# A change to a kernel

A Trainium2 kernel in raw Bass. Each change is traced through the code before it is run; then its result is given, and at the end why.

## The inputs

From the reference program:

~~~python
kernel_name = 'mk_adaln_attn_ffn_d1_seqx_r4_a67d91'
~~~

The reference program's inputs, by name, type and shape:

~~~text
x: float32 [32, 64, 256]
fside_Bx8_0: float32 [32, 8]
condB_sharedgateprob: float32 [32]
itok_B_0_2: int32 [32]
L0_cond_Wg: float32 [8, 256, 1024]
L0_cond_Wu: float32 [8, 256, 1024]
L0_cond_Wd: float32 [8, 1024, 256]
L0_cond_Sg: float32 [256, 1024]
L0_cond_Su: float32 [256, 1024]
L0_cond_Sd: float32 [1024, 256]
L0_attn_W_qkv: float32 [256, 768]
L0_attn_b_qkv: float32 [768]
L0_attn_W_out: float32 [256, 256]
L0_attn_b_out: float32 [256]
L0_attn_w_sur: float32 [256]
L0_attn_b_sur: float32 []
L0_attn_threshold: float32 []
L0_cond2_wi: float32 [5, 256, 1024]
L0_cond2_wo: float32 [5, 1024, 256]
L0_cond2_swi: float32 [2, 256, 1024]
L0_cond2_swo: float32 [2, 1024, 256]
L0_cond2_g1: float32 [768, 256]
L0_cond2_g2: float32 [256, 3]
L0_ffn_ln1_w: float32 [256]
L0_ffn_ln1_b: float32 [256]
L0_ffn_ln2_w: float32 [256]
L0_ffn_ln2_b: float32 [256]
L0_ffn_conv_w: float32 [256, 1, 3]
L0_ffn_attn_w: float32 [256, 768]
L0_ffn_proj_w: float32 [256, 256]
L0_ffn_router_w: float32 [256, 4]
L0_ffn_expert_wv: float32 [4, 256, 2048]
L0_ffn_expert_proj: float32 [4, 1024, 256]
~~~

## The kernel

This version passes the check below. Parts that the changes do not touch are left out, as marked.

~~~python
import math
from contextlib import ExitStack
import numpy as np
import concourse.bass as bass
from concourse import mybir
F32 = mybir.dt.float32
F32R = mybir.dt.float32r
BF16 = mybir.dt.bfloat16
I32 = mybir.dt.int32
ALU = mybir.AluOpType
ACT = mybir.ActivationFunctionType
AX_X = mybir.AxisListType.X
P = 128
B, T, D = 32, 64, 256
N = B * T
KC = D // P
H, DH = 16, 16
F = 1024
FC = F // P
TW = 512
TT = N // TW
BT = TW // T
STEPS = TT * FC
NP = N // P
E_COND, E_TYPE, E_SHARED, E_MOE = 8, 5, 2, 4
SLOT = 256
HEAD = 2
LINE = 512
SLOTS = max((N + E_TYPE * (SLOT - T)) // SLOT, (N + E_MOE * (SLOT - 1)) // SLOT)
# ... lines 30 to 37 stand in the diff
    c[:, C_ID:C_ID + P] = np.eye(P)
    c[:, C_MEAN:C_MEAN + P] = 1.0 / D
    c[:, C_CAUSAL:C_CAUSAL + T] = np.where(np.arange(T)[None] <= (row % T)[:, None], 0.0, NEG)
    c[:, C_HEAD4:C_HEAD4 + H // 4] = (row % T // DH)[:, None] == np.arange(H // 4)[None]
    c[:, C_HALF:C_HALF + 2] = (row // T)[:, None] == np.arange(2)[None]
    inv = (1.0 / np.float32(10000.0) ** (np.arange(0, DH, 2, dtype=np.float32) / np.float32(DH))).astype(np.float32)
# ... lines 44 to 50 stand in the diff
    c[:, C_TWICE:C_TWICE + T] = (row % T)[:, None] == np.arange(T)[None]
    c[:, C_BLOCK:C_BLOCK + NP] = np.arange(NP) - NP
    c[:, C_PLACE] = row
    c[:, C_STEP:C_STEP + HALF_SLOTS + 1] = np.arange(HALF_SLOTS + 1) * (P / SLOT)
    c[:, C_WITHIN:C_WITHIN + P] = np.arange(P) / SLOT
    c[:, C_SPACE:C_SPACE + 2 * H] = np.repeat([-0.5, 0.5], H)
# ... lines 57 to 62 stand in the diff
def aligned(at):
    return (at + 31) // 32 * 32
def fill_line(nc, ctx, side=None):
    short = nc.sbuf_top % LINE if side else -aligned(nc.sbuf_base) % LINE
    if short:
        ctx.enter_context(nc.sbuf_tensor(f"fill_{aligned(nc.sbuf_base)}", [P, short // 4], F32, side=side))
class StageSemaphores:
    def __init__(self, nc, tag):
        self.nc, self.tag, self.held = nc, tag, []
    def __call__(self, name):
        self.held.append(self.nc.alloc_semaphore(name=f"{self.tag}_{name}"))
        return self.held[-1]
# ... lines 75 to 87 left out
class ExpertStage:
    def __init__(self, nc, ctx, tag, ups):
        self.up = ctx.enter_context(nc.sbuf_tensor(f"{tag}_stage_up", [P, ups, KC, F], F32))
# ... lines 91 to 115 left out
def paired_experts(nc, m, x, saved, stage, experts, hyp):
# ... lines 117 to 121 left out
    sem = StageSemaphores(nc, "cond")
# ... lines 123 to 127 left out
        sem(n) for n in ("t_made", "t_chain", "x_rounded", "x_lo_dve", "x_lo_pool", "zeroed"))
# ... lines 129 to 143 left out
    with ExitStack() as s:
        sb = lambda name, shape, dt=F32: s.enter_context(nc.sbuf_tensor(f"cond_{name}", shape, dt))
# ... lines 146 to 171 left out
        def sum_tasks(e, c, first, last, sums):
            if c < 2 and not first:
                sums(e, c + 2)
            elif c > 5 and not last:
                sums(e + 1, c - 6)
# ... lines 177 to 181 left out
        with nc.Block() as block:
            @block.sync
            def _(sp):
                sp.dma_start(m.const[:, 0:P], m.consts_dram[:, 0:P]).then_inc(ident_loaded, 16)
# ... lines 186 to 188 left out
                sp.dma_start(m.const[:, P:], m.consts_dram[:, P:]).then_inc(const_loaded, 16)
# ... lines 190 to 199 left out
                with sp.Fori(1, E - 1) as e:
                    load(e, experts(e))
                load(E - 1, experts(E - 1))
# ... lines 203 to 344 left out
            def _(act):
# ... lines 346 to 359 left out
                def sums(e, j):
# ... lines 361 to 630 left out
            def _(pool):
# ... lines 632 to 649 left out
                def sums(e, j):
# ... lines 651 to 696 left out
                def expert(e, first, last):
                    for c in range(CY):
                        raw_tasks(e, c, first, last, raws)
                        sum_tasks(e, c, first, last, sums)
# ... lines 701 to 787 left out
    sem = StageSemaphores(nc, tag)
# ... lines 789 to 797 left out
        sb = lambda name, shape, dt=F32: s.enter_context(nc.sbuf_tensor(f"{tag}_{name}", shape, dt))
# ... lines 799 to 1017 left out
class AttentionWeights:
    def __init__(self, nc, m, ctx, raw, tag, w_qkv, w_out, b_qkv=None, b_out=None, w_sur=None, side=None):
        sb = lambda name, shape, dt=F32: ctx.enter_context(nc.sbuf_tensor(f"{tag}_{name}", shape, dt, side=side))
# ... lines 1021 to 1026 left out
        if b_qkv is not None:
# ... lines 1028 to 1035 left out
            row = lambda name, n: sb(name, [P, n], F32R)
            self.vb_hi, self.vb_lo, self.vb_both, self.share = row("vb_hi", D), row("vb_lo", D), row("vb_both", D), row("share", P)
# ... lines 1038 to 1047 left out
    def round(self, act):
        act.wait_ge(self.loaded, 16 * len(self.loads))
        if self.biased:
            act.activation(self.share[:], self.m.const[:, C_ONE:C_ONE + 1].to_broadcast([P, P]), ACT.Copy, scale=2.0 / P)
# ... lines 1052 to 1060 left out
            sp.dma_start(dst, src, allow_slow_non_contiguous=True).then_inc(self.loaded, 16)
class Router:
    def __init__(self, nc, ctx, ln_w, ln_b, w_r, x_rows, table, sel):
        sb = lambda name, shape: ctx.enter_context(nc.sbuf_tensor(f"router_{name}", shape, F32))
        self.x_rows, self.table, self.sel = x_rows, table, sel
        self.w, self.b, self.wr = sb("w", [P, D]), sb("b", [P, D]), sb("wr", [P, KC, E_MOE])
        wide = lambda v: v.unsqueeze(0).to_broadcast([P, D])
        self.loads = [(self.w[:], wide(ln_w)), (self.b[:], wide(ln_b)), (self.wr[:], w_r.rearrange("(k p) e -> p k e", p=P))]
        self.loaded = ctx.enter_context(nc.semaphore("router_loaded"))
        fill_line(nc, ctx)
        self.res, self.x = sb("res", [P, 2, KC, P]), sb("x", [P, 2, D])
        self.stats, self.mean, self.rstd = sb("stats", [P, 2, 6]), sb("mean", [P, 2, 2]), sb("rstd", [P, 2])
# ... lines 1073 to 1097 stand in the diff
    return xT[:, c, both].rearrange("p (s t) -> p s t", t=T)[:, :, half]
def hyper_units(nc, m, tag, resT, qk, v_blk, space, spike, wo, bo, load_up, load_down):
    QK, GH, HP, VW, S = 2 * D, H // 4, H // 2, DH + 1, T // 2
    head4 = m.const[:, C_HEAD4:C_HEAD4 + GH]
    keys = (S, T)
    causal = [m.const[:, at:at + n].unsqueeze(1).to_broadcast([P, H, n]) for at, n in zip((C_FIRST, C_SECOND), keys)]
    lag = dict(turn=1, q_blk=1, k_blk=2, score=3, clamp=3, root_sq=3, root_ln=4, root=4, root_add=4, dist_ln=4,
               dist=5, mask=5, top=6, shift=5, prob=6, p_turn=7, p_take=7, mix=8, y=8, y_turn=8, y_take=9, out=9,
               add=9, stretch=1)
    order = dict(tensor='out mix score p_turn y_turn turn',
                 scalar='root_ln dist root p_take prob q_blk root_sq dist_ln',
                 vector='y_take k_blk add top stretch y clamp', gpsimd='mask root_add shift')
    last = max(lag.values())
    sem = StageSemaphores(nc, tag)
    stretched, turned, k_turned, q_taken, k_blocked = (
        sem(n) for n in ("stretched", "turned", "k_turned", "q_taken", "k_blocked"))
    scored, clamped, root_squared, root_logged, rooted = (
        sem(n) for n in ("scored", "clamped", "root_squared", "root_logged", "rooted"))
# ... lines 1116 to 1119 left out
    with ExitStack() as s2:
# ... lines 1121 to 1123 left out
        z, t, u = (sb2(n, [P, 2, H * T]) for n in ("z", "t", "u"))
        prob, pT = sb2("prob", [P, 2, H, T]), sb2("pT", [P, 2, HP, P])
        mx, rec = sb2("mx", [P, 2, H]), sb2("rec", [P, 2, H])
# ... lines 1127 to 1129 left out
        y_ps = m.bank[6][:, 0:H * VW]
        y_ps_h = y_ps.rearrange("p (h v) -> p h v", v=VW)
        yT_ps, o_ps = m.bank[7][:, 0:D], m.bank[7][:, D:2 * D]
        by_head = lambda a, q: a[:, 0:H * keys[q]].rearrange("p (h t) -> p h t", t=keys[q])
        halves = lambda a, q: a.rearrange("p a (h t) -> p a h t", t=keys[q])
        s_ps = [halves(m.ps[:, 2:4, 0:H // 2 * n], q) for q, n in enumerate(keys)]
        wide = lambda a, q: by_head(a[:, q], q)
# ... lines 1137 to 1139 left out
        def run(eng, name, phases):
            for it in range(NP + last):
                for ph in order[name].split():
                    if 0 <= it - lag[ph] < NP:
                        phases[ph](it - lag[ph], (it - lag[ph]) % 2)
        with nc.Block() as block:
# ... lines 1146 to 1151 left out
            def _(pe):
# ... lines 1153 to 1183 left out
                def mix(n, q):
                    pe.wait_ge(p_taken, n + 1)
                    wait(pe, y_scaled, n)
                    for hp in range(HP):
                        for sq in range(4):
                            row = slice(sq * S, (sq + 1) * S)
                            ins = pe.matmul(y_ps[row, hp * 2 * VW:(hp + 1) * 2 * VW], pT[:, q, hp, row],
# ... lines 1191 to 1221 left out
            def _(act):
                copy = lambda dst, src: act.activation(dst, src, ACT.Copy)
                def root_square(n, q):
                    act.wait_ge(clamped, n + 1)
                    wait(act, masked, n - 1)
                    act.activation(wide(t, q), wide(z, q), ACT.Square).then_inc(root_squared, 1)
                def root_log(n, q):
                    act.wait_ge(root_squared, n + 1)
                    act.activation(wide(t, q), wide(t, q), ACT.Ln, bias=m.minus_one[:]).then_inc(root_logged, 1)
                def root(n, q):
                    act.wait_ge(root_logged, n + 1)
                    act.activation(wide(t, q), wide(t, q), ACT.Exp, scale=0.5).then_inc(rooted, 1)
                def dist_log(n, q):
                    act.wait_ge(root_added, n + 1)
                    act.activation(wide(t, q), wide(z, q), ACT.Ln).then_inc(dist_logged, 1)
                def dist(n, q):
                    act.wait_ge(dist_logged, n + 1)
                    act.activation(wide(t, q), wide(t, q), ACT.Square, scale=0.5).then_inc(dist_done, 1)
                def exponential(n, q):
# ... lines 1241 to 1244 left out
                    act.activation(prob[:, q, :, 0:keys[q]], wide(u, q), ACT.Exp).then_inc(prob_done, 1)
# ... lines 1246 to 1253 left out
            def _(dve):
                def stretch(i, q):
                    wait(dve, turned, i - 1)
                    dve.tensor_tensor(x[:, q].rearrange("p (h d) -> p h d", d=DH), qk[:, i].rearrange("p (h d) -> p h d", d=DH),
                                      space[:, i].unsqueeze(2).to_broadcast([P, 2 * H, DH]), ALU.mult).then_inc(stretched, 1)
# ... lines 1259 to 1265 left out
                def clamp(n, q):
                    dve.wait_ge(scored, n + 1)
                    wait(dve, dist_logged, n - 1)
                    dve.tensor_scalar(halves(z[:, q, 0:H * keys[q]].rearrange("p (a n) -> p a n", a=2), q), s_ps[q], float(np.float32(1.0 + 1e-7)), None, ALU.max).then_inc(clamped, 1)
                def top(n, q):
                    dve.wait_ge(masked, n + 1)
                    wait(dve, shifted, n - 1)
                    dve.tensor_reduce(mx[:, q], wide(u, q), AX_X, ALU.max).then_inc(max_done, 1)
                def scale_y(n, q):
                    dve.wait_ge(mixed, n + 1)
                    wait(dve, y_scaled, n - 1)
                    dve.reciprocal(rec[:, q], y_ps_h[:, :, DH]).then_inc(rec_steps, 1)
                    dve.wait_ge(rec_steps, n + 1)
                    wait(dve, y_turned, n - 1)
                    dve.scalar_tensor_tensor(y[:, q].rearrange("p (h d) -> p h d", d=DH), y_ps_h[:, :, 0:DH], spike[:, n:n + 1],
                                             rec[:, q].unsqueeze(2).to_broadcast([P, H, DH]), ALU.mult, ALU.mult).then_inc(y_scaled, 1)
# ... lines 1282 to 1294 left out
            def _(pool):
                def root_add(n, q):
                    pool.wait_ge(rooted, n + 1)
                    pool.tensor_tensor(wide(z, q), wide(z, q), wide(t, q), ALU.add).then_inc(root_added, 1)
                def mask(n, q):
                    pool.wait_ge(dist_done, n + 1)
                    wait(pool, prob_done, n - 1)
                    pool.tensor_tensor(wide(u, q), causal[q], wide(t, q), ALU.subtract).then_inc(masked, 1)
                def shift(n, q):
                    pool.wait_ge(max_done, n + 1)
                    pool.tensor_tensor(wide(u, q), wide(u, q), mx[:, q].unsqueeze(2).to_broadcast([P, H, keys[q]]),
# ... lines 1306 to 1309 left out
def hyper_attention(nc, m, tag, srcT, resT, w, load_up, load_down):
    QK = 2 * D
    HP = H // 2
    VW = DH + 1
    SUB = TW // P
    half2 = m.const[:, C_HALF:C_HALF + 2]
    with ExitStack() as s:
        sb = lambda name, shape, dt=F32: s.enter_context(nc.sbuf_tensor(f"{tag}_{name}", shape, dt))
# ... lines 1318 to 1323 left out
        space = sb("space", [P, NP, 2 * H])
        sem = StageSemaphores(nc, tag + "_in")
# ... lines 1326 to 1332 left out
        with ExitStack() as s1:
# ... lines 1334 to 1340 left out
            r2, ln, root, inv, ep, en, sm, ser, below, cosh = (
                sb1(n, [P, NP, 2 * H]) for n in ("r2", "ln", "root", "inv", "ep", "en", "sm", "ser", "below", "cosh"))
            LINKS = 15
            qk_ps, v_ps = [m.bank[0], m.bank[1]], [m.bank[2][:, 0:D], m.bank[3][:, 0:D]]
            heads = lambda x: x.rearrange("p (h d) -> p h d", d=DH)
            with nc.Block() as block:
# ... lines 1347 to 1362 left out
                def _(pe):
                    pe.wait_ge(w.loaded, 16 * len(w.loads))
                    pe.wait_ge(w.ready, 1)
                    for i in range(NP):
# ... lines 1367 to 1369 left out
                        for ps, done, taken, cols in ((qk_ps, qk_done, qk_taken, slice(0, QK)),
# ... lines 1371 to 1374 left out
                            more = cols.start == QK
                            for k in range(KC):
                                for x, wx in ((src_hi, wq_hi), (src_hi, wq_lo), (src_lo, wq_hi)):
                                    ins = pe.matmul(ps[i % 2], x[:, q, k, t], wx[:, k, cols], start=(n == 0),
                                                    stop=(n == 3 * KC - 1 and not more))
                                    n += 1
                            if more:
# ... lines 1382 to 1385 left out
                    for i in range(NP):
                        for sq in range(4):
                            row, token = sq * T // 2, (i // 2 * 4 + sq) * T + i % 2 * T // 2
                            for k in range(KC):
                                ins = pe.matmul(m.bank[7][row:row + T // 2, i:i + 1], srcT[:, k, token:token + T // 2], ws[:, k:k + 1],
# ... lines 1391 to 1393 left out
                def _(act):
# ... lines 1395 to 1398 left out
                    def block_values(tt, h):
                        if h == 0:
                            act.wait_ge(v_doubled[tt % 2], 64 * (tt // 2 + (2 if tt == TT - 1 else 1)))
                        vo = v_blk[:, tt * SUB:(tt + 1) * SUB].rearrange("p i j g h v -> p (i j g) h v")[:, :, h, 0:DH]
                        vi = v_two[:, tt % 2].rearrange("p i j (g h d) -> p (i j g) h d", h=2, d=DH)[:, :, h]
# ... lines 1404 to 1420 left out
                    for rows, half in ((slice(0, P // 2), w.vb_hi), (slice(P // 2, P), w.vb_lo)):
                        act.activation(w.vb_both[rows], half[rows], ACT.Copy).then_inc(bias_joined, 1)
# ... lines 1423 to 1447 left out
                def _(dve):
# ... lines 1449 to 1463 left out
                    def space_norm(i):
                        dve.wait_ge(squared, i + 1)
                        x = heads(sq[:, i % 2])
                        dve.tensor_reduce(r2[:, i], x[:, :, 1:], AX_X, ALU.add).then_inc(made, 1)
                    def link(ins):
                        links[0] += 1
                        ins.then_inc(norm, 1)
                        dve.wait_ge(norm, links[0])
# ... lines 1472 to 1488 left out
                    def choose(at):
                        link(dve.scalar_tensor_tensor(ser[:, at], r2[:, at], 1.0, ser[:, at], ALU.is_lt, ALU.mult))
                        link(dve.tensor_tensor(ser[:, at], ser[:, at], sm[:, at], ALU.add))
                        link(dve.tensor_tensor(cosh[:, at], ep[:, at], en[:, at], ALU.add))
# ... lines 1493 to 1534 left out
def rotary(nc, m, srcT, src_at, resT, w, router, stored):
    tag = "rope"
    QK, GH = 2 * D, H // 4
# ... lines 1538 to 1546 left out
    order = dict(tensor="h_turn y_turn p_turn turn out mix route score",
# ... lines 1548 to 1552 left out
    sem = StageSemaphores(nc, tag)
# ... lines 1554 to 1565 left out
        sem(n) for n in ("x2_taken", "scaled", "weighed", "totalled", "lifted", "h_turned", "h_taken", "routed", "kept"))
    chosen, last_steps, last_lifted = sem("chosen"), sem("last_steps"), sem("last_lifted")
    with ExitStack() as s:
        sb = lambda name, shape, dt=F32: s.enter_context(nc.sbuf_tensor(f"{tag}_{name}", shape, dt))
# ... lines 1570 to 1587 left out
        heads = lambda a: a.rearrange("p (h d) -> p h d", d=DH)
# ... lines 1589 to 1592 left out
        y_ps = m.bank[6][:, 0:H * VW]
        y_ps_h = y_ps.rearrange("p (h v) -> p h v", v=VW)
        yT_ps, o_ps = m.bank[7][:, 0:D], m.bank[7][:, D:2 * D]
        hT_ps, lg_ps = m.bank[0][:, D:2 * D], m.bank[1][:, D:D + E_MOE]
        LATE = NP - (lag["keep"] - lag["aggr"]) - 1
        late_ps = m.bank[1][:, D + E_MOE:D + E_MOE * (NP - LATE + 1)]
# ... lines 1599 to 1607 left out
        def run(eng, name, phases, between=None):
            mine = order[name].split()
            def step(it, half, par):
                for ph in mine:
                    if not isinstance(it, int) or 0 <= it - lag[ph] < NP:
                        phases[ph](it - lag[ph], (par + lag[ph]) % 2, half + (par - lag[ph]) // 2)
# ... lines 1614 to 1618 left out
            with eng.Fori(first // 2, NP // 2) as half:
                for par in range(2):
                    step(half * 2 + par, half, par)
            for it in range(NP, NP + last):
                step(it, it // 2, it % 2)
        with nc.Block() as block:
            @block.sync
            def _(sp):
# ... lines 1627 to 1649 left out
                def bring_sum(i, q, nth):
                    wait(sp, out_done, i - 1)
                    sp.dma_start(router.res[:, q], resT[:, :, bass.ds(i * P, P)]).then_inc(sum_brought[q], 16)
                def bring_x(i, q, nth):
                    wait(sp, totalled, i - 1)
                    sp.dma_start(router.x[:, q], router.x_rows[bass.ds(i * P, P)]).then_inc(x_brought[q], 16)
                def store(i, q, nth):
                    sp.wait_ge(totalled, i + 1)
                    lifted_rows(sp, i)
                    sp.dma_start(router.table[bass.ds(i * P, P)], router.rows[:, q]).then_inc(stored[q], 16)
                router.load(sp)
# ... lines 1661 to 1672 left out
            def _(pe):
# ... lines 1674 to 1740 left out
                def out(i, q, nth):
# ... lines 1742 to 1746 left out
                    for c in range(KC):
                        ins = pe.matmul(o_ps[:, c * P:(c + 1) * P], router.res[:, q, c], m.ident, start=False, stop=(c == KC - 1))
                    ins.then_inc(out_done, 1)
                def h_turn(i, q, nth):
# ... lines 1751 to 1754 left out
                    for c in range(KC):
                        ins = pe.transpose(hT_ps[:, c * P:(c + 1) * P], router.rows[:, q, c * P:(c + 1) * P], m.ident)
                    ins.then_inc(h_turned, 1)
                def route(i, q, nth):
                    pe.wait_ge(h_taken, i + 1)
                    wait(pe, kept, LATE if late(i) else i)
                    lg = late_ps[:, (i - LATE) * E_MOE:(i - LATE + 1) * E_MOE] if late(i) else lg_ps
                    behind = i + lag["route"] - lag["turn"] + 1
                    wait(pe, k_blocked, behind if not isinstance(i, int) else min(behind, NP))
                    for c in range(KC):
                        if not isinstance(i, int) and c == KC - 1:
                            score_ready(i + lag["route"] - lag["score"])
                        ins = pe.matmul(lg, router.hT[:, q, c], router.wr[:, c], start=(c == 0), stop=(c == KC - 1))
# ... lines 1768 to 1780 left out
                pe.wait_ge(router.loaded, 16 * len(router.loads))
                run(pe, "tensor", dict(turn=turn, score=score, p_turn=p_turn, mix=mix, y_turn=y_turn, out=out, h_turn=h_turn, route=route))
            @block.scalar
            def _(act):
# ... lines 1785 to 1788 left out
                def block_values(tt, h):
                    if h == 0:
                        act.wait_ge(v_doubled[tt % 2], 64 * (tt // 2 + (2 if tt == TT - 1 else 1)))
                    vo = v_blk[:, tt * SUB:(tt + 1) * SUB].rearrange("p i j g h v -> p (i j g) h v")[:, :, h, 0:DH]
                    vi = v_two[:, tt % 2].rearrange("p i j (g h d) -> p (i j g) h d", h=2, d=DH)[:, :, h]
# ... lines 1794 to 1822 left out
                def take_x2(i, q, nth):
                    act.wait_ge(out_done, i + 1)
                    wait(act, scaled, i - 1)
                    act.activation(router.x2[:, q], o_ps, ACT.Copy).then_inc(x2_taken, 1)
                def inverse(i, q, nth):
                    act.wait_ge(averaged, i + 1)
                    wait(act, lifted, i - 1)
                    act.activation(router.rstd[:, q:q + 1], router.mean[:, q, 1:2], ACT.Ln, bias=router.eps[:]).then_inc(logged, 1)
                    act.wait_ge(logged, i + 1)
                    act.activation(router.rstd[:, q:q + 1], router.rstd[:, q:q + 1], ACT.Exp, scale=-0.5).then_inc(rstd_done, 1)
                def h_take(i, q, nth):
                    act.wait_ge(h_turned, i + 1)
                    wait(act, routed, i - 1)
                    act.activation(router.hT[:, q].rearrange("p c n -> p (c n)"), hT_ps, ACT.Copy).then_inc(h_taken, 1)
# ... lines 1837 to 1869 left out
            def _(dve):
# ... lines 1871 to 1876 left out
                def times_cos(i):
                    dve.wait_ge(qk_done, i + 1)
                    dve.wait_ge(copied, i + 1)
                    dve.tensor_tensor(heads(qk[:, i]), heads(qk_ps[i % 2]),
                                      m.const[:, C_COS:C_COS + DH].unsqueeze(1).to_broadcast([P, 2 * H, DH]),
# ... lines 1882 to 1893 left out
                def clamp(i, q, nth):
                    dve.wait_ge(scored, i + 1)
                    wait(dve, prob_done, i - 1)
                    dve.scalar_tensor_tensor(u[:, q], s_ps, DH ** -0.5, causal, ALU.mult, ALU.add).then_inc(masked, 1)
                def top(i, q, nth):
# ... lines 1899 to 1905 left out
                    dve.tensor_reduce(mx[:, q], u[:, q], AX_X, ALU.max).then_inc(max_done, 1)
                def scale_y(i, q, nth):
                    dve.wait_ge(mixed, i + 1)
                    wait(dve, y_scaled, i - 1)
                    dve.reciprocal(rec[:, q], y_ps_h[:, :, DH]).then_inc(rec_steps, 1)
                    dve.wait_ge(rec_steps, i + 1)
                    wait(dve, y_turned, i - 1)
                    dve.tensor_tensor(heads(y[:, q]), y_ps_h[:, :, 0:DH], rec[:, q].unsqueeze(2).to_broadcast([P, H, DH]),
                                      ALU.mult).then_inc(y_scaled, 1)
                def statistics(i, q, nth):
                    dve.wait_ge(x2_taken, i + 1)
                    dve.bn_stats(router.stats[:, q], router.x2[:, q]).then_inc(gathered, 1)
                def aggregate(i, q, nth):
# ... lines 1919 to 1922 left out
                    dve.bn_aggr(router.mean[:, q], router.stats[:, q]).then_inc(averaged, 1)
                def finish(i, q, nth):
# ... lines 1925 to 1929 left out
                    xn = router.xn[:, q]
                    dve.tensor_scalar(xn, router.x2[:, q], router.mean[:, q, 0:1], router.rstd[:, q:q + 1],
                                      ALU.subtract, ALU.mult).then_inc(last_steps, 1)
                    dve.wait_ge(last_steps, 1)
                    dve.tensor_tensor(xn, xn, router.w[:], ALU.mult).then_inc(last_steps, 1)
# ... lines 1935 to 1937 left out
                    dve.tensor_tensor(router.rows[:, q, 0:D], xn, router.b[:], ALU.add).then_inc(last_lifted, 1)
                def keep(i, q, nth):
# ... lines 1940 to 1942 left out
                    dve.tensor_copy(router.logits[:, bass.ds(i, 1)].rearrange("p o e -> p (o e)"), lg_ps).then_inc(kept, 1)
# ... lines 1944 to 1951 left out
                    elif i == 7:
                        split_src(3)
                    elif i == 10:
                        block_k(0, 0, 0)
                    elif i == 12:
                        clamp(0, 0, 0)
                        top(0, 0, 0)
                    elif i == 13:
                        block_k(1, 1, 0)
                run(dve, "vector", dict(k_blk=block_k, clamp=clamp, top=top, y=scale_y, stats=statistics, aggr=aggregate, finish=finish, keep=keep),
                    lambda it: rotate(NP - 1) if it == EARLY else None)
# ... lines 1963 to 1969 stand in the diff
                    pool.wait_ge(copied, i + 1)
                    if i >= 2:
                        pool.wait_ge(made, i - 1)
                    e = DH // 2
                    sin = m.const[:, C_SIN:C_SIN + DH].unsqueeze(1)
                    a, r = heads(x32[:, i % 2]), heads(rot[:, i % 2])
                    pool.tensor_tensor(r[:, :, 0:e], a[:, :, e:], sin[:, :, 0:e].to_broadcast([P, 2 * H, e]), ALU.mult)
                    pool.tensor_tensor(r[:, :, e:], a[:, :, 0:e], sin[:, :, e:].to_broadcast([P, 2 * H, e]),
                                       ALU.mult).then_inc(turned_sin, 1)
                def shift(i, q, nth):
                    pool.wait_ge(max_done, i + 1)
                    pool.tensor_tensor(u[:, q], u[:, q], mx[:, q].unsqueeze(2).to_broadcast([P, H, T]),
                                       ALU.subtract).then_inc(shifted, 1)
                def total(i, q, nth):
# ... lines 1984 to 1989 left out
                    pool.tensor_tensor(router.rows[:, q, D:], router.x2[:, q], router.x[:, q], ALU.add).then_inc(totalled, 1)
                def by_vector(i):
                    return isinstance(i, int) and i == NP - 1
                def normalize(i, q, nth):
                    if by_vector(i):
                        return
                    pool.tensor_scalar(router.xn[:, q], router.x2[:, q], router.mean[:, q, 0:1], router.rstd[:, q:q + 1],
                                       ALU.subtract, ALU.mult).then_inc(scaled, 1)
                def weigh(i, q, nth):
# ... lines 1999 to 2001 left out
                    pool.tensor_tensor(router.xn[:, q], router.xn[:, q], router.w[:], ALU.mult).then_inc(weighed, 1)
                def lift(i, q, nth):
# ... lines 2004 to 2007 left out
                    pool.tensor_tensor(router.rows[:, q, 0:D], router.xn[:, q], router.b[:], ALU.add).then_inc(lifted, 1)
                pool.memset(router.eps[:], LN_EPS).then_inc(eps_set, 1)
                column = v_blk[:].rearrange("p i j g h v -> p (i j g) h v")[:, :, :, DH]
# ... lines 2011 to 2015 left out
                pool.wait_ge(router.loaded, 16 * len(router.loads))
# ... lines 2017 to 2020 left out
        sb = lambda name, shape: ctx.enter_context(nc.sbuf_tensor(f"join_{name}", shape, F32, side="right"))
# ... lines 2022 to 2030 left out
def join(nc, m, eo_rows, sent, sumT, s0, s1, gate, rope):
    sem = StageSemaphores(nc, "join")
# ... lines 2033 to 2044 left out
    with ExitStack() as s:
        sb = lambda name, shape: s.enter_context(nc.sbuf_tensor(f"join_{name}", shape, F32))
        y, first = sb("y", [P, NP, D]), sb("first", [B, D])
        first_T, heavy = sb("first_T", [P, KC, B]), sb("heavy", [P, KC, 3, B])
        lg, top, tot, w = sb("lg", [P, 3, B]), sb("top", [P, B]), sb("tot", [P, B]), sb("gates", [P, 3, B])
# ... lines 2050 to 2053 left out
        mean = m.const[:, C_MEAN:C_MEAN + P]
# ... lines 2055 to 2065 left out
        with nc.Block() as block:
# ... lines 2067 to 2126 left out
            def _(act):
# ... lines 2128 to 2132 left out
                act.activation(lg[:], lg[:], ACT.Exp, scale=float(D)).then_inc(e_done, 1)
# ... lines 2134 to 2167 left out
            def _(dve):
                def link(n, ins):
                    ins.then_inc(chain, 1)
                    dve.wait_ge(chain, n)
# ... lines 2172 to 2180 left out
                each = lambda x: x[:].unsqueeze(1).to_broadcast([P, 3, B])
                link(1, dve.tensor_reduce(top[:], per.rearrange("p j b -> p b j"), AX_X, ALU.max))
                link(2, dve.tensor_tensor(lg[:], per, each(top), ALU.subtract))
                dve.wait_ge(e_done, 1)
                link(3, dve.tensor_reduce(tot[:], lg[:].rearrange("p j b -> p b j"), AX_X, ALU.add))
                link(4, dve.reciprocal(tot[:], tot[:]))
                dve.tensor_tensor(w[:], lg[:], each(tot), ALU.mult).then_inc(gates_set, 1)
# ... lines 2188 to 2220 left out
                                dve.wait_ge(conv_s[c], t + 1)
                        ins.then_inc(conv_done[c], 1)
                mix(0)
                mix(1)
                steps((0, centre), (2, convolve), (0, lambda t: mix(t + 2) if t + 2 < TT else None), (1, normalize))
    sem.give_back()
class Lists:
    def __init__(self, nc, m, sem, sb, sel, experts, banks, room, known_first):
        self.known_first = known_first
        self.m, self.sel, self.experts = m, sel, experts
        self.counted, self.ranked, self.chain = sem("counted"), sem("ranked"), sem("chain")
# ... lines 2232 to 2247 stand in the diff
        self.links, self.upto = 0, None
        self.rank_ps, self.count_ps = (bank.rearrange("p (i e) -> p i e", e=experts) for bank in self.banks)
        self.found_ps = banks[0][:, 256:256 + 2 * HALF_SLOTS]
    def rank(self, pe):
        m, chosen = self.m, self.sel[:].rearrange("p i e -> p (i e)")
        pe.matmul(self.banks[1], m.const[:, C_EACH:C_EACH + P], chosen, start=True, stop=True).then_inc(self.counted, 1)
        pe.matmul(self.banks[0], m.const[:, C_BEFORE:C_BEFORE + P], chosen, start=True, stop=True).then_inc(self.ranked, 1)
    def linked(self, dve, ins):
        self.links += 1
# ... lines 2257 to 2310 stand in the diff
        dve.tensor_tensor(self.token_hot[:, :, 0], self.half_hot[:],
                          m.const[:, C_BLOCK:C_BLOCK + NP].unsqueeze(2).to_broadcast([P, NP, HALF_SLOTS]), ALU.mult)
        dve.tensor_scalar(self.token_hot[:, :, 1], self.half_hot[:], m.const[:, C_PLACE:C_PLACE + 1], None, ALU.mult)
    def hot_rows(self, dve, k):
        part, i = [P, NP // 4, P], slice(k * NP // 4, (k + 1) * NP // 4)
        dve.tensor_tensor(self.row_hot[:, i], self.row_of[:, i].unsqueeze(2).to_broadcast(part),
                          self.m.const[:, C_WITHIN:C_WITHIN + P].unsqueeze(1).to_broadcast(part), ALU.is_equal).then_inc(self.hot_made, 1)
    def find(self, pe):
        for i in range(NP):
            if i % (NP // 4) == 0:
                pe.wait_ge(self.hot_made, i // (NP // 4) + 1)
# ... lines 2322 to 2324 left out
    def take(self, dve):
        dve.wait_ge(self.found, 1)
        dve.tensor_scalar(self.number[:], self.found_ps[:, 0:HALF_SLOTS], float(P), float(N), ALU.mult, ALU.add).then_inc(self.inverted, 1)
        dve.wait_ge(self.inverted, 5)
        dve.tensor_tensor(self.number[:], self.number[:], self.found_ps[:, HALF_SLOTS:], ALU.add).then_inc(self.inverted, 1)
        dve.wait_ge(self.inverted, 6)
        dve.tensor_scalar(self.m.slot_source[:], self.number[:], float(N - 1), None, ALU.min).then_inc(self.listed, 1)
        dve.tensor_scalar(self.m.slot_token[:], self.number[:], 0.0, None, ALU.add)
class SlotStage:
    def __init__(self, nc, ctx, m, tag, ups, experts, up, down, table, target, sent, stored):
        sb = lambda name, shape: ctx.enter_context(nc.sbuf_tensor(f"{tag}_{name}", shape, F32))
        pair = lambda name: [ctx.enter_context(nc.semaphore(f"{tag}_{name}{i}")) for i in range(2)]
        self.m, self.experts, self.up_source, self.down_source = m, experts, up, down
        self.ups, self.table, self.target, self.width = ups, table, target, table.shape[1]
        self.fence = sb("gather_fence", [P, HALF_SLOTS])
        fill_line(nc, ctx)
        self.up, self.down = sb("stage_up", [P, 2, ups, KC, F]), sb("stage_dn", [P, 2, FC, D])
        self.x_row = sb("x_row", [P, 2, SLOT // P, self.width])
# ... lines 2343 to 2345 left out
    def expert(self, sp, s):
        return sp.value_load(self.m.slot_expert[0:1, bass.ds(s, 1)], min_val=0, max_val=self.experts - 1)
    def gather(self, pool, s, q):
        one = self.m.const[:, C_ONE:C_ONE + 1]
        for i in range(SLOT // P):
            k = s * (SLOT // P) + i
# ... lines 2352 to 2362 left out
def wait_sent(eng, sent):
    for q in range(2):
        eng.wait_ge(sent[q], 16 * (SLOT // P) * ((SLOTS + 1 - q) // 2))
# ... lines 2366 to 2379 left out
class LoadLate(Prelude):
# ... lines 2381 to 2383 left out
    def sync_late(self, sp):
        sp.wait_ge(self.slots.x_loaded[(SLOTS - 1) % 2], 16 * (SLOT // P) * ((SLOTS + 1) // 2))
# ... lines 2386 to 2424 left out
def routed_ffn(nc, m, tag, swiglu, stage, prelude):
    ups = 2 if swiglu else 1
    n = SLOTS
    HALVES, LAG, UB, HB = SLOT // P, 3, 4, 4
    DN = LAG + 1
    sem = StageSemaphores(nc, tag)
# ... lines 2431 to 2440 left out
    with ExitStack() as s_:
        sb = lambda name, shape, dt=F32: s_.enter_context(nc.sbuf_tensor(f"{tag}_{name}", shape, dt))
# ... lines 2443 to 2445 left out
        x_hi, x_lo = sb("x_hi", [P, 2, KC, SLOT], F32R), sb("x_lo", [P, 2, KC, SLOT], F32R)
        h_hi, h_lo = sb("h_hi", [P, HB, SLOT], F32R), sb("h_lo", [P, HB, SLOT], F32R)
# ... lines 2448 to 2452 left out
        if swiglu:
            silu = sb("silu", [P, 2, SLOT])
        up_ps = [[m.bank[i][:, j * SLOT:(j + 1) * SLOT] for j in range(ups)] for i in range(UB)]
# ... lines 2456 to 2459 left out
        def run(eng, slot):
            slot(0, 0, 0)
            full = (n - 3) // 2
            with eng.Fori(0, full) as pairs:
                slot(pairs * 2 + 1, pairs, 1)
                slot(pairs * 2 + 2, pairs + 1, 0)
            for s in range(2 * full + 1, n):
# ... lines 2467 to 2469 left out
        with nc.Block() as block:
            @block.sync
            def _(sp):
# ... lines 2473 to 2480 left out
                full = (n - 3) // 2
                with sp.Fori(0, full) as pairs:
                    for u in range(2):
                        load(pairs * 2 + 3 + u, (3 + u) % 2)
                for s in range(3 + 2 * full, n):
# ... lines 2486 to 2488 left out
            def _(pool):
# ... lines 2490 to 2493 left out
                def send(s, q, i):
                    pool.wait_ge(y_taken, s + 1 + (i if is_last(s) else 0))
                    pool.tensor_tensor(fence[:, q, i], m.const[:, C_ONE:C_ONE + 1], m.const[:, C_ONE:C_ONE + 1], ALU.mult)
# ... lines 2497 to 2644 left out
            def _(dve):
# ... lines 2646 to 2650 left out
                def round_dn(s, nth, q, f):
                    if f % 2 == 1:
                        if f == 1:
                            dve.wait_ge(dn_loaded[q], 16 * (nth + 1))
                        one = m.const[:, C_ONE:C_ONE + 1].to_broadcast([P, D])
# ... lines 2656 to 2716 left out
def program(nc, a, out):
    with ExitStack() as ctx:
        m = Memory()
        sb = lambda name, shape, dt=F32: ctx.enter_context(nc.sbuf_tensor(name, shape, dt))
# ... lines 2721 to 2728 left out
        m.const = sb("const", [P, C_END])
# ... lines 2730 to 2738 left out
        m.typed_rows = scratch("typed_rows", N, D)
# ... lines 2740 to 2765 left out
        with ExitStack() as both:
# ... lines 2767 to 2772 left out
            with ExitStack() as s:
                wg, wu, wd = a["L0_cond_Wg"], a["L0_cond_Wu"], a["L0_cond_Wd"]
                sg, su, sd = one(a["L0_cond_Sg"]), one(a["L0_cond_Su"]), one(a["L0_cond_Sd"])
                def experts(e):
# ... lines 2777 to 2786 left out
        with ExitStack() as s, ExitStack() as right:
# ... lines 2788 to 2816 left out
            router = Router(nc, s, a["L0_ffn_ln2_w"], a["L0_ffn_ln2_b"], a["L0_ffn_router_w"], typed_table, moe_table, m.moe_sel)
            rotary(nc, m, s0, s0_at, m.sumT, rope, router, moe_stored)
        with ExitStack() as s:
            wv = a["L0_ffn_expert_wv"]
            halves = lambda e: tuple(up(wv)(e)[:, :, j * F:(j + 1) * F] for j in range(2))
# ... lines 2822 to 2851 left out
~~~

## The check

Each version is built for the chip and then run in the instruction-level simulator with its race detector on. The run must end, and the outputs must be finite and agree with the reference within bounds. A version can fail by a data race, a semaphore race, a deadlock, NaN or inf, wrong values, a read of memory that it has not written, or a refusal by the build. The simulator fills memory that was never written with NaN and refuses most reads of bytes that still belong to an earlier tile.

## Change 1, to the kernel above

~~~diff
--- before.py
+++ after.py
@@ -30,8 +30,8 @@
 LN_EPS = 1e-5
 NEG = -1.0e30
 HALF_SLOTS = SLOTS * SLOT // P
-C_ID, C_MEAN, C_CAUSAL, C_HEAD4, C_HALF, C_COS, C_SIN, C_BEFORE, C_EACH, C_IOTA, C_ONE, C_TWICE, C_BLOCK, C_PLACE, C_STEP, C_WITHIN, C_SPACE, C_FIRST, C_SECOND, C_END = np.cumsum(
-    [0, P, P, T, H // 4, 2, DH, DH, P, P, SLOTS, 2, T, NP, 1, HALF_SLOTS + 1, P, 2 * H, T // 2, T]).tolist()
+C_ID, C_MEAN, C_CAUSAL, C_HEAD4, C_HALF, C_COS, C_SIN, C_BEFORE, C_EACH, C_IOTA, C_ONE, C_TWICE, C_BLOCK, C_PLACE, C_STEP, C_WITHIN, C_SPACE, C_FIRST, C_SECOND, C_ORDER, C_END = np.cumsum(
+    [0, P, P, T, H // 4, 2, DH, DH, P, P, SLOTS, 2, T, NP, 1, HALF_SLOTS + 1, P, 2 * H, T // 2, T, E_MOE]).tolist()
 def shape_constants():
     c = np.zeros((P, C_END), np.float32)
     row = np.arange(P)
@@ -44,7 +44,7 @@
     ang = ((row % T).astype(np.float32)[:, None] * inv[None]).astype(np.float32)
     c[:, C_COS:C_COS + DH] = np.concatenate([np.cos(ang), np.cos(ang)], 1)
     c[:, C_SIN:C_SIN + DH] = np.concatenate([-np.sin(ang), np.sin(ang)], 1)
-    c[:, C_BEFORE:C_BEFORE + P] = (row[:, None] < row[None]) / SLOT
+    c[:, C_BEFORE:C_BEFORE + P] = ((row[:, None] < row[None]) - 1.0) / SLOT
     c[:, C_EACH:C_EACH + P] = 1.0 / SLOT
     c[:, C_ONE:C_ONE + 2] = 1.0
     c[:, C_IOTA:C_IOTA + SLOTS] = np.arange(SLOTS)
@@ -57,6 +57,7 @@
     query = row % (T // 2)
     c[:, C_FIRST:C_FIRST + T // 2] = np.where(np.arange(T // 2)[None] <= query[:, None], 0.0, NEG)
     c[:, C_SECOND:C_SECOND + T] = np.where(np.arange(T)[None] <= query[:, None] + T // 2, 0.0, NEG)
+    c[:, C_ORDER:C_ORDER + E_MOE] = E_MOE - np.arange(E_MOE)
     return c
 class Memory:
     pass
@@ -1073,25 +1074,25 @@
         fill_line(nc, ctx)
         self.x2, self.xn, self.rows, self.hT = sb("x2", [P, 2, D]), sb("xn", [P, 2, D]), sb("rows", [P, 2, 2 * D]), sb("hT", [P, 2, KC, P])
         self.eps, self.logits = sb("eps", [P, 1]), sb("logits", [P, NP, E_MOE])
-        self.best, self.free, self.hot = sb("best", [P, NP]), sb("free", [P, NP]), sb("hot", [P, NP, E_MOE])
+        self.best, self.hot = sb("best", [P, NP]), sb("hot", [P, NP, E_MOE])
     def load(self, sp):
         for dst, src in self.loads:
             sp.dma_start(dst, src, allow_slow_non_contiguous=True).then_inc(self.loaded, 16)
-    def choose(self, dve, sem):
+    def choose(self, dve, sem, m_const):
         step = [0]
         def link(ins):
             step[0] += 1
             ins.then_inc(sem, 1)
             dve.wait_ge(sem, step[0])
-        lg, hot, free, sel = self.logits, self.hot, self.free, self.sel
-        link(dve.tensor_reduce(self.best[:], lg[:], AX_X, ALU.max))
-        link(dve.tensor_tensor(hot[:], lg[:], self.best[:].unsqueeze(2).to_broadcast([P, NP, E_MOE]), ALU.is_equal))
-        link(dve.tensor_scalar(free[:], hot[:, :, 0], -1.0, 1.0, ALU.mult, ALU.add))
-        link(dve.tensor_copy(sel[:, :, 0], hot[:, :, 0]))
-        for e in range(1, E_MOE):
-            link(dve.tensor_tensor(sel[:, :, e], hot[:, :, e], free[:], ALU.mult))
-            if e < E_MOE - 1:
-                link(dve.tensor_tensor(free[:], free[:], sel[:, :, e], ALU.subtract))
+        lg, hot, best, sel = self.logits, self.hot, self.best, self.sel
+        wide = [P, NP, E_MOE]
+        order = m_const[:, C_ORDER:C_ORDER + E_MOE].unsqueeze(1).to_broadcast(wide)
+        each = lambda x: x[:].unsqueeze(2).to_broadcast(wide)
+        link(dve.tensor_reduce(best[:], lg[:], AX_X, ALU.max))
+        link(dve.tensor_tensor(hot[:], lg[:], each(best), ALU.is_equal))
+        link(dve.tensor_tensor(hot[:], hot[:], order, ALU.mult))
+        link(dve.tensor_reduce(best[:], hot[:], AX_X, ALU.max))
+        link(dve.tensor_tensor(sel[:], order, each(best), ALU.is_equal))
 def unit_tokens(xT, c, n):
     both = slice(n // 2 * 2 * P, (n // 2 + 1) * 2 * P)
     half = slice(n % 2 * T // 2, (n % 2 + 1) * T // 2)
@@ -1963,7 +1964,7 @@
                 dve.wait_ge(routed, NP)
                 dve.tensor_copy(router.logits[:, LATE:].rearrange("p i e -> p (i e)"), late_ps).then_inc(kept, 1)
                 dve.wait_ge(kept, LATE + 1)
-                router.choose(dve, chosen)
+                router.choose(dve, chosen, m.const)
             @block.gpsimd
             def _(pool):
                 def times_sin(i):
@@ -2232,16 +2233,17 @@
         self.owned, self.hot_made, self.found, self.listed = sem("owned"), sem("hot_made"), sem("found"), sem("listed")
         self.inverted = sem("inverted")
         self.full = N // SLOT
-        self.sums = [sb(f"sums{k}", [P, NP, experts]) for k in range(2)]
-        self.more, self.used = sb("more", [P, experts, self.full]), sb("used", [P, experts])
-        self.end, self.start = sb("end", [P, experts]), sb("start", [P, experts])
+        self.pad, self.short = NP // 2, 4
+        self.sums = [sb(f"sums{k}", [P, self.pad + NP, experts]) for k in range(2)]
+        self.more = sb("more", [P, experts, self.full])
+        self.ends = [sb(f"ends{k}", [P, self.short + experts]) for k in range(2)]
         self.place, self.at = sb("place", [P, NP, experts]), sb("at", [P, NP])
         self.past, self.owner = sb("past", [P, SLOTS, experts]), sb("owner", [P, SLOTS])
-        self.halves, self.row_of = sb("halves", [P, NP]), sb("row_of", [P, NP])
-        ends = np.cumsum([0, NP * P // 2, NP * (HALF_SLOTS + 1), NP * HALF_SLOTS]).tolist()
+        self.half, self.row_of = sb("half", [P, NP]), sb("row_of", [P, NP])
+        ends = np.cumsum([0, NP * P // 2, NP * HALF_SLOTS]).tolist()
         piece = [room[:, i:j] for i, j in zip(ends, ends[1:])]
         self.row_hot = piece[0].bitcast(BF16).rearrange("p (i r) -> p i r", i=NP)
-        self.past_half, self.half_hot = (x.rearrange("p (i s) -> p i s", i=NP) for x in piece[1:])
+        self.half_hot = piece[1].rearrange("p (i s) -> p i s", i=NP)
         self.token_hot = sb("token_hot", [P, NP, 2, HALF_SLOTS], BF16)
         self.number = sb("number", [P, HALF_SLOTS])
         self.banks = [bank[:, 0:NP * experts] for bank in banks]
@@ -2257,54 +2259,58 @@
         ins.then_inc(self.chain, 1)
         dve.wait_ge(self.chain, self.links)
     def count_up(self, dve):
+        pad = self.pad
+        x, y = self.sums
+        for empty in (x[:, 0:pad], y[:, 0:pad], self.ends[0][:, 0:self.short], self.ends[1][:, 0:self.short]):
+            self.linked(dve, dve.memset(empty, 0.0))
         dve.wait_ge(self.counted, 1)
-        x, y = self.sums
-        self.linked(dve, dve.tensor_copy(x[:], self.count_ps))
+        self.linked(dve, dve.tensor_copy(x[:, pad:], self.count_ps))
         k = 1
         while k < NP:
-            dve.tensor_copy(y[:, 0:k], x[:, 0:k])
-            self.linked(dve, dve.tensor_tensor(y[:, k:], x[:, k:], x[:, 0:NP - k], ALU.add))
+            self.linked(dve, dve.tensor_tensor(y[:, pad:], x[:, pad:], x[:, pad - k:pad + NP - k], ALU.add))
             x, y = y, x
             k *= 2
-        self.upto = x
+        self.upto = x[:, pad:]
     def bound(self, dve):
-        experts, full, end, x = self.experts, self.full, self.end, self.upto
+        experts, full, x, short = self.experts, self.full, self.upto, self.short
+        a, b = self.ends
+        used = a[:, short:]
         iota = self.m.const[:, C_IOTA:C_IOTA + SLOTS]
         self.linked(dve, dve.tensor_tensor(self.more[:], x[:, NP - 1].unsqueeze(2).to_broadcast([P, experts, full]),
                                            iota[:, 0:full].unsqueeze(1).to_broadcast([P, experts, full]), ALU.is_gt))
-        self.linked(dve, dve.tensor_reduce(self.used[:], self.more[:], AX_X, ALU.add))
+        self.linked(dve, dve.tensor_reduce(used, self.more[:], AX_X, ALU.add))
         if self.known_first:
-            self.linked(dve, dve.tensor_scalar(self.used[:, 0:1], self.used[:, 0:1], 1.0, None, ALU.max))
-        self.linked(dve, dve.tensor_copy(end[:], self.used[:]))
-        for e in range(1, experts):
-            self.linked(dve, dve.tensor_tensor(end[:, e:e + 1], end[:, e:e + 1], end[:, e - 1:e], ALU.add))
-        self.linked(dve, dve.tensor_tensor(self.start[:], end[:], self.used[:], ALU.subtract))
+            self.linked(dve, dve.tensor_scalar(a[:, short:short + 1], a[:, short:short + 1], 1.0, None, ALU.max))
+        k = 1
+        while k < experts:
+            self.linked(dve, dve.tensor_tensor(b[:, short:], a[:, short:], a[:, short - k:short + experts - k], ALU.add))
+            a, b = b, a
+            k *= 2
+        self.end, self.start = a[:, short:], a[:, short - 1:short + experts - 1]
     def put(self, dve):
         x, place, wide = self.upto, self.place, [P, NP, self.experts]
         dve.wait_ge(self.ranked, 1)
-        self.linked(dve, dve.tensor_tensor(place[:], x[:], self.count_ps, ALU.subtract))
-        self.linked(dve, dve.tensor_tensor(place[:], place[:], self.rank_ps, ALU.add))
-        self.linked(dve, dve.tensor_tensor(place[:], place[:], self.start[:].unsqueeze(1).to_broadcast(wide), ALU.add))
+        self.linked(dve, dve.tensor_tensor(place[:], x, self.rank_ps, ALU.add))
+        self.linked(dve, dve.tensor_tensor(place[:], place[:], self.start.unsqueeze(1).to_broadcast(wide), ALU.add))
         self.linked(dve, dve.tensor_tensor(place[:], place[:], self.sel[:], ALU.mult))
         self.linked(dve, dve.tensor_reduce(self.at[:], place[:], AX_X, ALU.add))
     def own(self, dve):
         m, experts = self.m, self.experts
         wide = [P, SLOTS, experts]
         self.linked(dve, dve.tensor_tensor(self.past[:], m.const[:, C_IOTA:C_IOTA + SLOTS].unsqueeze(2).to_broadcast(wide),
-                                           self.end[:].unsqueeze(1).to_broadcast(wide), ALU.is_ge))
+                                           self.end.unsqueeze(1).to_broadcast(wide), ALU.is_ge))
         self.linked(dve, dve.tensor_reduce(self.owner[:], self.past[:], AX_X, ALU.add))
         dve.tensor_scalar(m.slot_expert[:], self.owner[:], float(experts - 1), None, ALU.min).then_inc(self.owned, 1)
     def row_numbers(self, dve):
-        wide = [P, NP, HALF_SLOTS + 1]
-        dve.tensor_tensor(self.past_half[:], self.at[:].unsqueeze(2).to_broadcast(wide),
-                          self.m.const[:, C_STEP:C_STEP + HALF_SLOTS + 1].unsqueeze(1).to_broadcast(wide),
-                          ALU.is_ge).then_inc(self.inverted, 1)
+        wide, whole = [P, NP, HALF_SLOTS], 1.5 * 2.0 ** 23 * P / SLOT
+        dve.tensor_scalar(self.half[:], self.at[:], 0.5 / SLOT - P / SLOT / 2, whole, ALU.add, ALU.add).then_inc(self.inverted, 1)
         dve.wait_ge(self.inverted, 1)
-        dve.tensor_tensor(self.half_hot[:], self.past_half[:, :, 0:HALF_SLOTS], self.past_half[:, :, 1:],
-                          ALU.subtract).then_inc(self.inverted, 1)
-        dve.tensor_reduce(self.halves[:], self.past_half[:, :, 1:], AX_X, ALU.add).then_inc(self.inverted, 1)
-        dve.wait_ge(self.inverted, 3)
-        dve.scalar_tensor_tensor(self.row_of[:], self.halves[:], -P / SLOT, self.at[:], ALU.mult, ALU.add).then_inc(self.inverted, 1)
+        dve.tensor_scalar(self.half[:], self.half[:], -whole, None, ALU.add).then_inc(self.inverted, 1)
+        dve.wait_ge(self.inverted, 2)
+        dve.tensor_tensor(self.row_of[:], self.at[:], self.half[:], ALU.subtract).then_inc(self.inverted, 1)
+        dve.tensor_tensor(self.half_hot[:], self.half[:].unsqueeze(2).to_broadcast(wide),
+                          self.m.const[:, C_STEP:C_STEP + HALF_SLOTS].unsqueeze(1).to_broadcast(wide),
+                          ALU.is_equal).then_inc(self.inverted, 1)
         dve.wait_ge(self.inverted, 4)
     def hot_tokens(self, dve):
         m = self.m
~~~

### Trace

1. Hunks in diff order.
   - Offsets: `C_ORDER` is added, E_MOE = 4 columns before `C_END`.
   - `C_BEFORE` becomes (before − 1)/SLOT.
   - `C_ORDER` is filled with 4, 3, 2, 1.
   - Router: `free` is dropped and `choose` takes `m_const`, with 5 links on `chosen`. The call site passes `m.const`.
   - Lists: `sums` is padded to [P, 8+NP, experts], two `ends` replace `used`, `end` and `start`, `half` replaces `halves`, and `past_half` leaves `room`.
   - `count_up` and `bound` become padded scans with four memsets. `put` loses the `count_ps` read. `own` reads `self.end` as an access pattern.
   - `row_numbers` derives the half by rounding, with `inverted` going 1..4.

2. Offsets. The unpacking has 21 names, `C_ID` to `C_END`, and the list has 21 entries. The old sum is 987 columns = 3948 bytes and the new one is 991 = 3964. Both round up to 3968 at 32 bytes, so `const` keeps its padded size. `C_ORDER` = 987. `sp.dma_start(m.const[:, P:], m.consts_dram[:, P:])` covers the new columns, because the slice is open-ended. The declaration of `consts_dram` is left out. The load is waited for through `const_loaded` in a much earlier block than the rotary stage, so `C_ORDER` has a writer before `choose`.

3. `(row[:, None] < row[None]) - 1.0` is a boolean array minus a float, which numpy allows, giving −1 or 0. It is the stationary operand of the matmul into `banks[0]`, so output row p' gets (number of chosen rows p < p' in block i, minus all chosen rows in block i)/256. The old `put` computed inclusive prefix − block count + before count. The new one computes inclusive prefix + (before − count), which is the same number. The terms are multiples of 1/256 of small size, so fp32 is exact. The printed reader of `C_BEFORE` is `rank` alone; parts that the changes leave alone are not all printed.

4. `choose`: is the result one-hot at the first maximum? `hot` = (logit == max), one or more ones. Times order 4, 3, 2, 1, then the maximum over experts: a tie between experts 1 and 3 gives max(3, 1) = 3. `sel` = (order == 3), which is expert 1 only. The old chain with `free` also kept the first. `best` is overwritten by the second reduce after `hot` has read it, and `link` waits after every instruction, so the same-engine hazard that the Trainium skill describes on VectorE's page (the DRAIN after every op does not make read-after-write safe) is covered each time. All operands are fp32 in SBUF. `each(best)` is built as an access pattern, and the instruction that uses it reads the then-current bytes.

5. `chosen` now ends at 5 where it ended at 9 (4 + 3 + 2). Is 9 awaited anywhere? The printed waits on it are only those in `link`, which use `step[0]`: 1, 2, 3, 4, 5. `choose` is the last call of the vector stream in that block. No printed line awaits the old total.

6. `count_up`. NP = 2048/128 = 16 and pad = 8. The memsets write columns 0..7 of both `sums` and 0..3 of both `ends`, each linked. Then `tensor_copy(x[:, pad:], count_ps)` fills 8..23.
   - k=1 reads x[7:23], writes y[8:24].
   - k=2 reads 6:22.
   - k=4 reads 4:20.
   - k=8 reads 0:16.
   
   The slice start never goes negative, and every byte read is either a zero pad or written by the previous link. Output i sums i and i−k, with zero below the start, so four trips give the inclusive prefix over 16. After four swaps x is `sums[0]`. Source and destination are different tensors, and every step is linked, so the ping-pong overwrite waits for its reader.

7. Can the memsets, now ahead of `wait_ge(self.counted, 1)`, collide with anything? They touch only `sums` and `ends`, obtained through `sb`, not through the lent `room`. PE writes PSUM only. Their count goes onto `chain` through `links`, so later thresholds shift along with it. A printed wait on `chain` by a constant does not exist. No deadlock: nothing that `counted` needs depends on these memsets.

8. `bound`. `more` is [P, experts, 8], and its reduce writes `used` = ends0[4:4+experts]. With `known_first`, column 4 is raised to at least 1 before the scan. For experts = 5, k = 1, 2, 4 read [3:8], [2:7], [0:5]. For experts = 4, k = 1, 2 read [3:7], [2:6]. Pads of both tensors are zero from step 6 and never overwritten, since writes start at `short`. The final `end` is the inclusive prefix. `start` = a[3:3+experts], whose first column is the zero pad and whose column e is end[e−1], matching the old end − used. These bindings are made in Python when `bound` is traced, and `put` and `own` use them. `put` already needed `self.start`'s contents after `bound`.

9. `put`: `tensor_tensor(place, x, rank_ps, ADD)` has one SBUF and one PSUM input, within the limit of a single PSUM tensor input stated on the Trainium skill's PSUM page. `x` is `upto`, shape [P, 16, experts], equal to `rank_ps`. The wait `ranked` ≥ 1 precedes it. The earlier `count_ps` copy reads `banks[1]`'s region under `counted`; dropping the second read removes an access and orders nothing else.

10. `row_numbers`. SLOTS = max(3008//256, 3068//256) = 11, HALF_SLOTS = 22. `whole` = 1.5·2^23·0.5 = 6291456, where the fp32 spacing is 0.5. The bias is 1/512 − 1/4. Write at = h/2 + w/256.
    - w = 0 gives an offset of −0.24805 from h/2.
    - w = 64 gives +0.00195.
    - w = 127 gives 0.49609 + 0.00195 − 0.25 = +0.24805.
    
    All are strictly inside ±0.25, so no tie arises. With at = 0 the sum is 6291455.752, whose nearest half is 6291456.0. Does it matter if the intermediate is kept wider? No: the first add is exact here, and the write to the fp32 `half` rounds to the same grid. Subtracting `whole` is exact. `row_of` = w/256, matching `C_WITHIN` = arange/256; `half` equals exactly one entry of `C_STEP` = 0, 0.5, …, 10.5. The old difference of steps gave the same one-hot.

11. `inverted`: first op 1, wait 1; second 2, wait 2; `row_of` and `half_hot` both read `half`, write different tensors, raise it to 4; wait 4. `take` goes on to 5 and 6 unchanged. The waits stay closed.

12. `room`: `row_hot` keeps columns 0..1023 (2048 bf16 = 16·128). `half_hot` is now 1024..1375, 352 columns = 16·22, inside the old `past_half` range of 368. The room need shrinks, and its first write there comes later than before. No new overlap.

13. Space. Per Lists, `sums` grows by 2·8·experts·4 = 320 bytes (5 experts) or 256 (4). The small tensors change by +32 or −32 after padding. Router loses 64. The full total is not formable because much of the allocation is left out; growth is a few hundred bytes. Names `ends0`, `ends1` and `half` collide with nothing printed.

14. Weighing. No fault follows from the printed lines. The riskiest new access is the shifted read `x[:, pad - k:pad + NP - k]`, closed by the linked memsets of `x[:, 0:pad]` and `y[:, 0:pad]`; the rounding in `row_numbers` is the riskiest value, closed by the ±0.248 bound. What remains open is the unseen SBUF total and unseen uses of removed names. The forecast is a pass.

Verdict before the run: it passes the check (chance of passing: 88 in 100).

### Result

The version passed the check. It also gave the right result on a Trainium2 chip.

## Why change 1 passed

A near version produced NaN or inf:

~~~text
NonfiniteError: typed_rows has 256 nan elements, 3.125%
~~~

From that version to this one:

~~~diff
--- before.py
+++ after.py
@@ -2303,5 +2303,5 @@
         dve.tensor_scalar(m.slot_expert[:], self.owner[:], float(experts - 1), None, ALU.min).then_inc(self.owned, 1)
     def row_numbers(self, dve):
-        wide, whole = [P, NP, HALF_SLOTS], 2.0 ** 23 * P / SLOT
+        wide, whole = [P, NP, HALF_SLOTS], 1.5 * 2.0 ** 23 * P / SLOT
         dve.tensor_scalar(self.half[:], self.at[:], 0.5 / SLOT - P / SLOT / 2, whole, ALU.add, ALU.add).then_inc(self.inverted, 1)
         dve.wait_ge(self.inverted, 1)
~~~

The tightest place is the rounding in `row_numbers`. `at` is h/2 + w/256, and the bias of −127/512 leaves w = 0..127 within ±0.248 of h/2. Adding `whole` must then round to a multiple of 0.5, which in fp32 holds only from 2^22 up to 2^23.

`1.5 * 2.0 ** 23 * P / SLOT` is 6291456, inside that range on both sides, so a sum slightly below `whole` still rounds on the 0.5 grid. The following add of `-whole` then gives exact entries of `C_STEP`.

The near version's `2.0 ** 23 * P / SLOT` is 4194304 = 2^22 itself. Below it the spacing is 0.25. In half 0, w = 0 sums to 4194303.752 and rounds to 4194303.75, so `half` is −0.25. This holds for w = 0..31 (w = 31 lies 0.127 below, w = 32 lies 0.123). No entry of `C_STEP` equals −0.25, so `half_hot` is zero and `take` leaves `number` at N. Those 32 tokens are missing from the list, and their rows in `typed_rows` likely stay unwritten.

The message fits: 256 elements are one row of D, and 3.125% makes the tested view 8192 = 32·256. That is likely the first token of each of B = 32 sequences; the reading line is not printed. The rule is fp32 spacing, applied to the code's constant.

The trace in hindsight. Step 10 decided it: it placed `whole` at 6291456 with spacing 0.5, bounded the offsets at ±0.248, and tested `at` = 0, one of the 32 values on which the near version breaks. It did not say that the spacing must also hold below `whole`, though its figure 6291455.752 shows it. Step 2 rested on a left-out wait for `const_loaded`, step 7 on the unseen call of `rank`, whose printed matmul raises `counted`, and step 13 could not form the space total. The pass settles that the build found room and that no removed name was still used in the built program.

To carry over. When a float is rounded by adding and subtracting a large constant, check the fp32 spacing on both sides of that constant, using the smallest input with its negative bias; a constant at a power of two has half the spacing just below it.
